# A change to a kernel

A Trainium2 kernel in raw Bass. Each change is traced through the code before it is run; then its result is given, and at the end why.

## The inputs

From the reference program:

~~~python
kernel_name = 'mk_xattn_seq_d2_seqx_r4_08a0d3'
~~~

The reference program's inputs, by name, type and shape:

~~~text
x: float32 [16, 512, 256]
ctx_768: float32 [16, 64, 192]
L0_xattn_Wqkv: float32 [256, 768]
L0_xattn_Wproj_sa: float32 [256, 256]
L0_xattn_bproj_sa: float32 [256]
L0_xattn_g1: float32 [256]
L0_xattn_b1: float32 [256]
L0_xattn_Wq_ca: float32 [256, 256]
L0_xattn_Wkv_ca: float32 [192, 512]
L0_xattn_Wproj_ca: float32 [256, 256]
L0_xattn_bproj_ca: float32 [256]
L0_xattn_g2: float32 [256]
L0_xattn_b2: float32 [256]
L0_xattn_Wff1: float32 [256, 1024]
L0_xattn_bff1: float32 [1024]
L0_xattn_Wff2: float32 [1024, 256]
L0_xattn_bff2: float32 [256]
L0_xattn_g3: float32 [256]
L0_xattn_b3: float32 [256]
L1_xattn_W_proj: float32 [192, 256]
L1_xattn_b_proj: float32 [256]
L1_xattn_g_state: float32 [256]
L1_xattn_beta_state: float32 [256]
L1_xattn_g_input: float32 [256]
L1_xattn_beta_input: float32 [256]
L1_xattn_g_out: float32 [256]
L1_xattn_beta_out: float32 [256]
L1_xattn_W_u: float32 [512, 256]
L1_xattn_b_u: float32 [256]
L1_xattn_W_r: float32 [512, 256]
L1_xattn_b_r: float32 [256]
L1_xattn_W_n: float32 [512, 256]
L1_xattn_b_n: float32 [256]
~~~

## The kernel

This version passes the check below. Parts that the changes do not touch are left out, as marked.

~~~python
import concourse.bass as bass
from concourse import mybir
from contextlib import ExitStack
def build(nc, x, ctx_768, l0_wqkv, l0_wproj_sa, l0_bproj_sa, l0_g1, l0_b1, l0_wq_ca, l0_wkv_ca, l0_wproj_ca,
          l0_bproj_ca, l0_g2, l0_b2, l0_wff1, l0_bff1, l0_wff2, l0_bff2, l0_g3, l0_b3, l1_w_proj, l1_b_proj,
          l1_g_state, l1_beta_state, l1_g_input, l1_beta_input, l1_g_out, l1_beta_out, l1_w_u, l1_b_u, l1_w_r,
          l1_b_r, l1_w_n, l1_b_n, out):
    f32 = mybir.dt.float32
    f32r = mybir.dt.float32r
    bf16 = mybir.dt.bfloat16
    ALU = mybir.AluOpType
    ACT = mybir.ActivationFunctionType
    AX = mybir.AxisListType
    B, T, D = x.shape
    C, DC = ctx_768.shape[1:]
    DFF = l0_wff1.shape[1]
    P = 128
    H = 16
    DH = D // H
    NT = T // P
    NF = D // P
    NFF = DFF // P
    NC = 2
    CK = [P, DC - P]
    HG = 4
    NG = H // HG
    NP = H // 2
    QW = 32
    EPS = 1e-5
    ATT_SCALE = float(DH) ** -0.5
    ROUTE_SCALE = float(D) ** -0.5
    MASKED = -1e30
    SA_K = 3 * DH
    SA_KM = SA_K + 2
    es = ExitStack()
    with es:
        def sb(name, shape, dt=f32):
            return es.enter_context(nc.sbuf_tensor(name, shape, dt))
        def sb_over(name, shape, dt, name2, shape2, dt2):
            with nc.sbuf_tensor(name, shape, dt) as first:
                pass
            return first, sb(name2, shape2, dt2)
# ... lines 43 to 55 left out
        COLS = ["g1", "b1", "g2", "b2", "g3", "b3", "g_state", "beta_state", "g_input", "beta_input",
# ... lines 57 to 68 left out
        def col(name, f):
            return cols[:, COLS.index(name), f:f + 1]
        ident = sb("ident", [P, P])
        halves_bf = sb("halves_bf", [P, 2, P], bf16)
        mask_bf = sb("mask_bf", [P, 2, P], bf16)
# ... lines 74 to 76 left out
        NORMS = ("ln1", "ln2", "ln3", "psn", "inn", "fin")
# ... lines 78 to 90 left out
        q_st = sb("q_st", [P, NP, T], f32r)
        k_st = sb("k_st", [P, NP, T], f32r)
# ... lines 93 to 103 left out
        gT_hi, probs = sb_over("gT_hi", [P, NFF, T], f32r, "probs", [P, 2, HG, T], f32)
        turned, packed = weighed_sb[:, 0], weighed_sb[:, 1]
        inv = sb("inv", [P, T // QW])
        attT = sb("attT", [P, NG // 2, T])
        ctx_sb = sb("ctx_sb", [P, DC])
        ctxT = sb("ctxT", [P, NC, P])
# ... lines 110 to 128 left out
        d_q = nc.dram_tensor("d_q", [2, D, T], f32, kind="Internal").ap()
        d_k = nc.dram_tensor("d_k", [2, D, T], f32, kind="Internal").ap()
        bank = [es.enter_context(nc.psum_tensor(f"bank{k}", [P, 512], f32)) for k in range(3)]
        acc = [es.enter_context(nc.psum_tensor("acc0", [P, 512], f32))]
        wide = [es.enter_context(nc.psum_tensor(f"wide{k}", [P, 2, 512], f32)) for k in range(2)]
        MAX_UNITS = []
        for qb in range(NT):
            per = T // ((qb + 1) * P)
            MAX_UNITS += [(qb, h, per) for h in range(0, H, 2 * per)]
        MAX_UNITS = [u for half in range(2) for u in MAX_UNITS if u[1] // (H // 2) == half]
        ST_UNITS = [(g, kb, pr) for g in range(NG) for kb in range(NT) for pr in range(2)]
        def steps_of(text):
            words = [w.split(".") for w in text.split()]
            return [(w[0][0], w[0][1:], int(w[1]) if len(w) > 1 else 0) for w in words]
        NS = NG * NT
        NMAX = len(MAX_UNITS)
        def attend(lo, hi):
            steps = []
            for st in range(lo, hi):
                if st >= 2:
                    steps += [("A", "pv", st - 2)]
                if st >= 2 and st % NT == 1:
                    steps += [("A", "norm", st // NT - 1)]
                steps += [("A", "st", st)] if st < NS else []
            return steps
        def maxes(lo, hi):
            return [("P", "max", u) for u in range(lo, hi)]
        ORDER = (
            steps_of("Aload_ctx Bproj.0 Bproj.1 Bln2_stat Bk2") + attend(0, 1) + steps_of("Fnew Ffin_stat") + attend(1, 2)
            + steps_of("Bln2_norm") + attend(2, 4) + steps_of("Ffin_norm")
            + steps_of("Bln2T Pload_p Bq2 Bv2") + attend(4, 5) + steps_of("Bmax2.0")
            + attend(5, 6) + steps_of("Bmax2.1") + attend(6, 7) + steps_of("Bmax2.2")
            + attend(7, 8) + steps_of("Bmax2.3 Bsplit2") + attend(8, 9) + steps_of("Pln1_stat")
            + attend(9, 10) + steps_of("Bnegm2 Pln1_norm") + attend(10, 11) + steps_of("Bst2.0 Bst2.1 Pln1T BtokT Pq Bpv2.0 Bpv2.1 Bst2.2 Bst2.3 Bnorm2.0 Bnorm2.1")
            + attend(11, 12) + steps_of("Bpv2.2 Bnorm2.2 Bpv2.3 Bnorm2.3")
            + attend(12, 13) + steps_of("Pk Pprepare.0 Pstack0") + attend(13, 14) + steps_of("Bproj2.0 Bproj2.1 Bln3_stat Aprepare.1") + attend(14, 15) + steps_of("Bln3_norm")
            + attend(15, 18) + steps_of("Pstack1 Pload_rest Btable_gelu Pv.0 Bln3T Pv.1 Bff1.0"))
        at = 0
        for f in range(1, NFF):
            hi = at + 2 * (f % 2) - (f == 7)
            ORDER += steps_of(f"Bff1.{f}") + maxes(at, hi)
            at = hi
        ORDER += steps_of("Btable_exp")
        for t in range(NT):
            hi = at + 1 + (t < NT - 1)
            ORDER += steps_of(f"Bff2.{t}") + maxes(at, hi)
            at = hi
        for text, more in (("BxT Bpsn_stat", 1), ("Broute", 2), ("Bpsn_norm Btok BrouteT", 0), ("BpsnT", 1),
                           ("Brouted Bra.0 Binn_stat", 1), ("Bra.1 Binn_norm", 1), ("BinnT Aload_x", 0), ("Brb.0", 1),
                           ("Brb.1", 1), ("Bu.0", 2), ("Psplit Bu.1 Pnegm", 0)):
            hi = min(at + more, NMAX)
            ORDER += steps_of(text) + maxes(at, hi)
            at = hi
        ORDER += steps_of("Bn.0 Bn.1 Abias_a Aready ActxT")
        ORDERS = {"fill1": (
            steps_of("Pload_p Aload_ctx Aload_x") + attend(0, 3) + steps_of("Pln1_stat") + attend(3, 4)
            + steps_of("Pln1_norm") + attend(4, 6) + steps_of("Pln1T Pq") + attend(6, 7) + steps_of("Pk") + attend(7, 8)
            + steps_of("Pstack0") + attend(8, 18) + steps_of("Pstack1 Aprepare.1 Pv.0 Pv.1") + maxes(0, NMAX)
            + steps_of("Psplit Pnegm Abias_a Aready ActxT"))}
        AHEAD = {"P": 3, "A": 2, "B": 1, "F": 0}
        PHASES = {"fill0": (-3, "P"), "fill1": (-2, "AP"), "fill2": (-1, "BAP"), "loop": (0, "FBAP"),
                  "drain0": (B - 3, "FBA"), "drain1": (B - 2, "FB"), "drain2": (B - 1, "F")}
        PHASES = {name: (j, [x for x in ORDERS.get(name, ORDER) if x[0] in stages])
                  for name, (j, stages) in PHASES.items()}
        BEFORE = {"fill0": [], "fill1": ["fill0"], "fill2": ["fill1"], "loop": ["fill2", "loop"],
                  "drain0": ["loop"], "drain1": ["drain0"], "drain2": ["drain1"]}
        PER, S = {}, {}
        def sem(name, per):
            PER[name] = per
            S[name] = es.enter_context(nc.semaphore(name))
        def n(name, b, c):
            j, off = b
            assert off * PER[name] + c > 0, "a wait for nothing"
            return j * PER[name] + (off * PER[name] + c)
        for ln in NORMS:
            sem(f"{ln}_var", NT + 1)
            sem(f"{ln}_rstd", 1)
            sem(f"{ln}_norm", NT)
        for name, per in [
            ("x_in", 16), ("x_res_in", 16), ("ctx_in", 32),
            ("h1", NF), ("h2", NF), ("h3", NF), ("psn_done", NF), ("inn_done", NF), ("xT_done", NF),
            ("q_hi_done", NF), ("k_hi_done", NF), ("q_lo_done", NF), ("k_lo_done", NF),
            ("q_hi_out", 16 * NF), ("q_lo_out", 16 * NF), ("k_hi_out", 16 * NF), ("k_lo_out", 16 * NF),
            ("q_stacked0", 16 * 6), ("k_stacked0", 16 * 6), ("q_stacked1", 16 * 6), ("k_stacked1", 16 * 6),
            ("v_done", 2), ("ctxT_done", 1), ("k2_done", 1), ("v2_done", 2),
            ("tokT_done", NF), ("tok_done", 1),
            ("max_done", len(MAX_UNITS)), ("nm_hi_done", 1), ("nm_lo_done", 1), ("nmT_done", 1),
            ("max_stacked", 64),
            ("exp_done", len(ST_UNITS)), ("pv_used", NG * NT),
            ("pv_turned", NG), ("sum_inv", NG), ("pv_divided", NG), ("att_done", NG // 2), ("x1_done", 2),
            ("q2_done", NF),
            ("max2_done", 2 * NT), ("nm2_hi_done", 1), ("nm2_lo_done", 1), ("nmT2_done", 1),
            ("exp2_done", NP // 2), ("pv2_turned", NG), ("sum2_inv", NG), ("pv2_divided", NG),
            ("att2_done", NG // 2), ("x2_done", 2),
            ("x_biased", 1), ("x1b_done", 1), ("x2b_done", 1), ("h3_hi_done", NF), ("h3_lo_done", NF),
            ("gelu_done", NFF), ("gelu_hi", NFF), ("gelu_lo", NFF), ("x3_done", NT),
            ("rmax_done", 1), ("rbias_done", 1), ("rexp_done", NT), ("rtotal_done", 1), ("rden_done", 1),
            ("routeT_done", 1), ("routed_done", NT), ("tr_done", NF), ("tu_done", NF), ("rp_done", NF),
            ("cand_done", NF), ("diff_done", NF), ("step_done", NF), ("new_done", NF), ("gained", 1),
            ("y_done", 1),
        ]:
            sem(name, per)
        sem("y_stored", 16)
        BANK_OF = {
            "ln1T": [(("ln1T", f), ("h1", f + 1)) for f in range(NF)],
            "q": [(("q", f), ("q_lo_done", f + 1)) for f in range(NF)],
            "k": [(("k", f), ("k_lo_done", f + 1)) for f in range(NF)],
# ... lines 236 to 251 left out
        }
        for g in range(NG):
            BANK_OF["pv2", g] = [(("pv2", g), ("pv2_turned", g + 1))]
        for i in range(2):
# ... lines 256 to 267 left out
        ACC_OF = {("pv", NT * g): [(("pv", g), ("pv_turned", g + 1))] for g in range(NG)}
        ACC_OF["ctxT", 0] = [(("ctxT", 0), ("ctxT_done", 1))]
        ACC_OF["ra", 0] = [(("r", 0), ("tr_done", 1))]
        WIDE_OF = {("max", u): [(("max", u), ("max_done", u + 1))] for u in range(len(MAX_UNITS))}
# ... lines 272 to 274 left out
        BY_STEPS = {("pv", g): ("pv_used", NT * (g + 1)) for g in range(NG)}
        PLACE = {}
        LAST = {}
        FILLS = {}
# ... lines 279 to 291 left out
        TILES = {"bank": bank, "acc": acc, "wide": wide}
        class Now:
            def __init__(self):
                self.phase, self.j = "fill0", 0
            def batch(self, stage):
                return self.j, min(PHASES[self.phase][0] + AHEAD[stage], B)
        def free(pe, now, b, use):
            ring, k, before, _ = PLACE[now.phase, use]
            if before is not None:
                stage, name, c = before
                pe.wait_ge(S[name], n(name, now.batch(stage), c))
            else:
                names = []
                for phase in BEFORE[now.phase]:
                    while (phase, ring, k) not in LAST and BEFORE[phase]:
                        phase = BEFORE[phase][0]
                    stage, name, _ = LAST.get((phase, ring, k), (None, None, 0))
                    if name is not None and name not in names:
                        names.append(name)
                        if now.phase != "loop" and now.batch(stage)[1] <= 0:
                            continue
                        pe.wait_ge(S[name], n(name, now.batch(stage), 0))
            return TILES[ring][k]
        def filled(now, use):
            ring, k, _, _ = PLACE[now.phase, use]
            return S[BY_STEPS[use][0]] if use in BY_STEPS else S[f"{ring}_full{k}"]
# ... lines 318 to 329 left out
        def outs_batch(now, b, use):
            if use == "q":
                return (b, 0) if now.phase != "fill0" else (None, 0)
            return b, 1
        def run(eng, now, steps):
            for phase, (_, order) in PHASES.items():
                now.phase = phase
                if phase == "loop":
                    for now.j in range(B - 3):
                        for stage, name, i in order:
                            if name in steps:
                                steps[name](now.batch(stage), i)
                    now.j = 0
                else:
                    for stage, name, i in order:
                        if name in steps:
                            steps[name](now.batch(stage), i)
        first_in = es.enter_context(nc.semaphore("first_in"))
        w_in = es.enter_context(nc.semaphore("w_in"))
        ff_in = es.enter_context(nc.semaphore("ff_in"))
        prepared = es.enter_context(nc.semaphore("prepared"))
        halved = es.enter_context(nc.semaphore("halved"))
        picked = es.enter_context(nc.semaphore("picked"))
        zeroed = es.enter_context(nc.semaphore("zeroed"))
        consts = es.enter_context(nc.semaphore("consts"))
        consts_dve = es.enter_context(nc.semaphore("consts_dve"))
        N_ZERO, N_CONST, N_CONST_DVE, N_PREPARED = 7, 3, 6, 5
        N_FIRST = 16 * (len(COLS) + 2)
        N_LOAD = 16 * (6 + 4 + 2 * NC + 2 * 2 * HG)
        block = es.enter_context(nc.Block())
# ... lines 360 to 362 left out
        def _(sp):
            loads = {first_in: 0, w_in: 0}
            def load(dst, src, arrived=w_in):
                loads[arrived] += 16
                sp.dma_start(dst, src).then_inc(arrived, 16)
# ... lines 368 to 396 left out
            def load_p(b, _):
                if now.phase == "fill0":
                    return
                if now.phase == "fill1":
                    sp.wait_ge(S["h1"], n("h1", b, 0))
                else:
                    sp.wait_ge(S["h2"], n("h2", now.batch("B"), NF))
                sp.dma_start(x_ln[:, :, :], x_v[b[0] + b[1]]).then_inc(S["x_in"], 16)
            def load_ctx(b, _):
                if now.phase != "fill1":
                    sp.wait_ge(S["ctxT_done"], n("ctxT_done", b, 0))
                for half in range(2):
                    sp.dma_start(ctx_sb[half * C:half * C + C, :], ctx_768[b[0] + b[1]]).then_inc(S["ctx_in"], 16)
            def load_x(b, _):
                if now.phase != "fill1":
                    sp.wait_ge(S["psn_norm"], n("psn_norm", b, 0))
                    sp.wait_ge(S["xT_done"], n("xT_done", b, 0))
                sp.dma_start(xs[:, :, :], x_v[b[0] + b[1]]).then_inc(S["x_res_in"], 16)
            def parts_out(b, name, dram):
                for f in range(NF):
                    for p, part in enumerate(("hi", "lo")):
                        src = (part_hi, part_lo)[p]
                        sp.wait_ge(S[f"{name}_{part}_done"], n(f"{name}_{part}_done", b, f + 1))
                        sp.dma_start(dram[p, f * P:f * P + P, :], src[:, f, :].bitcast(f32))\
                          .then_inc(S[f"{name}_{part}_out"], 16)
# ... lines 422 to 433 left out
            Q_SLOTS = (0, 0, 1)
            K_SLOTS = (1, 0, 0)
            def stack_half(half):
                def step(b, _):
                    if now.phase != "fill0":
                        sp.wait_ge(S["exp_done"], n("exp_done", b, (half - 1) * len(ST_UNITS) // 2))
                    stack(b, "q", half, d_q, Q_SLOTS, q_st)
                    stack(b, "k", half, d_k, K_SLOTS, k_st)
                return step
            def maxima(b, ready, done, dst, row_of):
                sp.wait_ge(S[ready], n(ready, b, 1))
                for part in range(4):
                    row = row_of(part)
                    sp.dma_start(dst[row:row + 1, :, :].bitcast(f32), nmT[part * NP:part * NP + NP, :].bitcast(f32))\
                      .then_inc(S[done], 16)
# ... lines 449 to 456 left out
        def _(pool):
# ... lines 458 to 463 left out
            pool.affine_select(out=ident[:, :], in_=ident[:, :], compare_op=ALU.not_equal, fill=1.0, base=0,
                               pattern=[[-1, P]], channel_multiplier=1).then_inc(consts, 1)
            for r in range(2):
                for h in range(2):
                    block = halves_bf[:, h, 64 * h:64 * h + 64]
                    pool.affine_select(out=block, in_=block, compare_op=ALU.not_equal, fill=1.0, base=-64 * r,
                                       pattern=[[-1, 64]], channel_multiplier=1).then_inc(halved, 1)
                    pool.wait_ge(halved, 2 * r + h + 1)
            pool.memset(mask_bf[:, 0, 64:P], MASKED).then_inc(consts, 1)
            for h in range(2):
                block = mask_bf[:, h, 64 * h:64 * h + 64]
                pool.affine_select(out=block, in_=block, compare_op=ALU.is_ge, fill=MASKED, base=-64,
                                   pattern=[[-1, 64]], channel_multiplier=1).then_inc(halved, 1)
                pool.wait_ge(halved, 5 + 3 * h)
                pool.memset(mask_bf[0:64, h, 64 * h:64 * h + 64], 0.0).then_inc(halved, 1)
                pool.wait_ge(halved, 6 + 3 * h)
                pool.affine_select(out=block, in_=block, compare_op=ALU.is_ge, fill=MASKED, base=0,
                                   pattern=[[-1, 64]], channel_multiplier=1).then_inc(halved, 1)
            pool.wait_ge(halved, 10)
            pool.affine_select(out=k2_ramp[:, :, :], in_=k2_ramp[:, :, :], compare_op=ALU.is_ge, fill=0.0, base=0,
                               pattern=[[-64, 2], [-DH, 4]], channel_multiplier=1).then_inc(picked, 1)
            pool.wait_ge(picked, 1)
            pool.affine_select(out=k2_ramp[:, :, :], in_=k2_ramp[:, :, :], compare_op=ALU.is_ge, fill=0.0,
                               base=DH - 1, pattern=[[64, 2], [DH, 4]], channel_multiplier=-1).then_inc(picked, 1)
            pool.wait_ge(picked, 2)
            pool.tensor_tensor(k2_rows[:, :], k2_ramp[:, 0, :], k2_ramp[:, 1, :], ALU.add).then_inc(picked, 1)
            for g in range(2):
                for a in range(2):
                    pool.affine_select(out=pick_cols[:, :, :], in_=pick_cols[:, :, :], compare_op=ALU.not_equal,
                                       fill=1.0, base=-(72 * g + H * a), pattern=[[-4, NF], [-1, 4]],
                                       channel_multiplier=1).then_inc(picked, 1)
                    pool.wait_ge(picked, 4 + 2 * g + a)
            pool.wait_ge(consts, N_CONST)
            now = Now()
            def root(ln):
                k = NORMS.index(ln)
                def step(b, _):
                    pool.wait_ge(S[f"{ln}_var"], n(f"{ln}_var", b, NT + 1))
                    pool.tensor_tensor(rstd_of[:, k, :], ve_of[:, k, :], neg_half[:, :], ALU.pow)\
                        .then_inc(S[f"{ln}_rstd"], 1)
                return step
            def bias(tile, row, ready, count, done):
                def step(b, _):
                    if now.phase == "fill1":
                        pool.wait_ge(w_in, N_LOAD)
                    pool.wait_ge(S[ready], n(ready, b, count))
                    for t in range(NT):
                        last = pool.tensor_tensor(tile[:, t, :], tile[:, t, :], row[:, :], ALU.add)
                    last.then_inc(S[done], 1)
                return step
            def finish(b, _):
                pool.wait_ge(S["fin_norm"], n("fin_norm", b, NT))
                for t in range(NT):
                    last = pool.tensor_tensor(y_sb[:, t, :], y_sb[:, t, :], gout_row[:, :], ALU.mult)
                last.then_inc(S["gained"], 1)
                pool.wait_ge(S["gained"], n("gained", b, 1))
                for t in range(NT):
                    last = pool.tensor_tensor(y_sb[:, t, :], y_sb[:, t, :], bout_row[:, :], ALU.add)
                last.then_inc(S["y_done"], 1)
                pool.wait_ge(S["y_done"], n("y_done", b, 1))
                pool.dma_start(out_v[b[0] + b[1]], y_sb[:, :, :]).then_inc(S["y_stored"], 16)
            run(pool, now, {**{f"{ln}_stat": root(ln) for ln in NORMS},
                            "bias_a": bias(xs, bproj_sa_row, "x_res_in", 16, "x_biased"),
                            "ln2_norm": bias(xs, bproj_ca_row, "ln2_norm", NT, "x1b_done"),
                            "ln3_norm": bias(xs, bff2_row, "ln3_norm", NT, "x2b_done"), "fin_norm": finish})
            pool.wait_ge(S["y_stored"], n("y_stored", (0, B), 0))
        @block.scalar
        def _(act):
            act.wait_ge(first_in, N_FIRST)
            act.wait_ge(consts_dve, N_CONST_DVE)
            act.wait_ge(consts, N_CONST)
            now = Now()
            def turned(use, dst, done, gain, bias):
                def step(b, _):
                    for f in range(NF):
                        ps = full(act, now, (use, f))
                        act.activation(dst[:, f, :], ps[:, :], ACT.Identity, scale=col(gain, f), bias=col(bias, f))\
                           .then_inc(S[done], 1)
                return step
            def turned_high(b, _):
                for f in range(NF):
                    ps = full(act, now, ("ln3T", f))
                    for dst, done in ((hT, "h3"), (h3_hi, "h3_hi_done")):
                        act.activation(dst[:, f, :], ps[:, :], ACT.Identity, scale=col("g3", f), bias=col("b3", f))\
                           .then_inc(S[done], 1)
            def high(use, before):
                def step(b, _):
                    for f in range(NF):
                        ps = full(act, now, (use, f))
                        ob, own = outs_batch(now, b, use)
                        if ob is not None and f == 0:
                            act.wait_ge(S[f"{before}_lo_done"], n(f"{before}_lo_done", ob, own * NF))
                            act.wait_ge(S[f"{before}_hi_out"], n(f"{before}_hi_out", ob, own * 16 * NF))
                        act.activation(part_hi[:, f, :], ps[:, :], ACT.Copy).then_inc(S[f"{use}_hi_done"], 1)
                return step
            def values(b, i):
                ps = full(act, now, ("v", i))
                for t in range(2):
                    last = act.activation(v_heads[:, 2 * i + t, :, 0:DH],
                                          ps[:, t * D:t * D + D].rearrange("p (h d) -> p h d", h=H), ACT.Copy)
                last.then_inc(S["v_done"], 1)
            def ctx_turned(b, _):
                ps = full(act, now, ("ctxT", 0))
                act.activation(ctxT[:, 0, :], ps[:, 0:P], ACT.Copy)
                act.activation(ctxT[0:CK[1], 1, :], ps[0:CK[1], P:2 * P], ACT.Copy).then_inc(S["ctxT_done"], 1)
            def queries2(b, _):
                for f in range(NF):
                    ps = full(act, now, ("q2", f))
                    act.activation(q2T[:, f, :], ps[:, :], ACT.Copy).then_inc(S["q2_done"], 1)
            def values2(b, _):
                ps = full(act, now, ("v2", 0))
                for e in range(2):
                    rows = slice(e * C, e * C + C)
                    act.activation(v_ca[rows, :, e * QW:e * QW + DH],
                                   ps[rows, 0:D].rearrange("p (t e d) -> p e t d", e=2, d=DH)[:, e], ACT.Copy)\
                       .then_inc(S["v2_done"], 1)
            def tokens_turned(b, _):
                ps = full(act, now, ("tokT", 0))
                for f in range(NF):
                    act.activation(tokT[:, f, :], ps[:, f * C:f * C + C], ACT.Identity, bias=col("btok", f))\
                       .then_inc(S["tokT_done"], 1)
            def maxima(use, dst, rows, done):
                def step(b, _):
                    ps = full(act, now, (use, 0))
                    act.activation(dst[:, :], ps[0:rows, :], ACT.Copy).then_inc(S[done], 1)
                return step
            def exps(b, st):
                kb = st % NT
                for pr in range(2):
                    ps = full(act, now, ("st", 2 * st + pr))
                    if st >= 2:
                        act.wait_ge(S["pv_used"], n("pv_used", b, st - 1))
                    act.activation(probs[:, st % 2, 2 * pr:2 * pr + 2, kb * P:T], ps[:, :, 0:T - kb * P], ACT.Exp,
                                   scale=ATT_SCALE).then_inc(S["exp_done"], 1)
            def exps2(b, u):
                ps = full(act, now, ("st2", u))
                if u == 0 and now.phase == "fill2":
                    act.wait_ge(prepared, N_PREPARED)
                elif u == 0:
                    act.wait_ge(S["y_stored"], n("y_stored", b, 0))
                act.activation(probs2[:, 2 * u:2 * u + 2, :], ps[:, :, :], ACT.Exp,
                               scale=ATT_SCALE).then_inc(S["exp2_done"], 1)
            def gelu(b, f):
                ps = full(act, now, ("ff1", f))
                if f >= 2:
                    act.wait_ge(S["gelu_lo"], n("gelu_lo", b, f - 1))
                act.activation(hidden_sb[:, f % 2, :], ps[:, :], ACT.Gelu, bias=bff1[:, f:f + 1])\
                   .then_inc(S["gelu_done"], 1)
                act.activation(gT_hi[:, f, :], ps[:, :], ACT.Gelu, bias=bff1[:, f:f + 1]).then_inc(S["gelu_hi"], 1)
            def table(function):
                def step(b, _):
                    act.activation(table_mark[:, :], neg_half[:, 0:1], function)
                return step
            def state_turned(b, _):
                for f in range(NF):
                    ps = full(act, now, ("xT", f))
                    act.activation(xT[:, f, :], ps[:, :], ACT.Copy).then_inc(S["xT_done"], 1)
            def route_exps(b, _):
                ps = full(act, now, ("route", 0))
                act.wait_ge(S["rbias_done"], n("rbias_done", b, 1))
                for t in range(NT):
                    act.activation(route[:, t, :], ps[:, t * C:t * C + C], ACT.Exp, bias=rmax[:, NT + t:NT + t + 1],
                                   scale=ROUTE_SCALE).then_inc(S["rexp_done"], 1)
            def route_turned(b, _):
                ps = full(act, now, ("routeT", 0))
                act.activation(routeT, ps[:, 0:2 * P].rearrange("p (i c) -> p i c", i=2), ACT.Copy)\
                   .then_inc(S["routeT_done"], 1)
            def routed_norm(b, _):
                act.wait_ge(S["rden_done"], n("rden_done", b, 1))
                for i in range(2):
                    ps = full(act, now, ("routed", i))
                    for t in (i, i + 2):
                        act.activation(routed[:, t, :], ps[:, (t // 2) * D:(t // 2) * D + D], ACT.Copy,
                                       scale=rden[:, NT + t:NT + t + 1]).then_inc(S["routed_done"], 1)
            def gate(i, use, dst, done):
                def step(b, f):
                    ps = full(act, now, (use, f))
                    act.activation(dst[:, f, :], ps[:, :], ACT.Tanh, scale=0.5, bias=half_bias[:, i, f:f + 1])\
                       .then_inc(S[done], 1)
                return step
            def candidate(b, f):
                ps = full(act, now, ("n", f))
                act.activation(cand[:, f, :], ps[:, :], ACT.Tanh, bias=col("b_n", f)).then_inc(S["cand_done"], 1)
# ... lines 647 to 660 left out
        def _(dve):
            dve.memset(k_st[:, :, :].bitcast(f32), 1.0).then_inc(consts_dve, 1)
            dve.wait_ge(zeroed, N_ZERO)
            dve.memset(v_heads[:, :, :, DH:DH + 1], 1.0).then_inc(consts_dve, 1)
# ... lines 665 to 675 left out
            def new_state(t):
                _, k, _, _ = PLACE[now.phase, ("new", t // 2)]
                return bank[k][:, (t % 2) * D:(t % 2) * D + D]
            def stat(ln, src, ready=None):
                k = NORMS.index(ln)
                stats, mv, ve = stats_of[:, k], mv_of[:, k], ve_of[:, k]
                def step(b, _):
# ... lines 683 to 689 left out
                    for t in range(NT):
                        dve.bn_aggr(mv[:, t, :], stats[:, t, :]).then_inc(S[f"{ln}_var"], 1)
                    dve.wait_ge(S[f"{ln}_var"], n(f"{ln}_var", b, NT))
                    dve.tensor_scalar(ve[:, :], mv[:, :, 1], EPS, None, ALU.add).then_inc(S[f"{ln}_var"], 1)
                return step
            def norm(ln, src, dst):
                k = NORMS.index(ln)
                mv, rstd = mv_of[:, k], rstd_of[:, k]
                def step(b, _):
                    dve.wait_ge(S[f"{ln}_rstd"], n(f"{ln}_rstd", b, 1))
                    for t in range(NT):
                        dve.tensor_scalar(dst[:, t, :], src(t), mv[:, t, 0:1], rstd[:, t:t + 1], ALU.subtract,
                                          ALU.mult)\
                           .then_inc(S[f"{ln}_norm"], 1)
                return step
            def low(use, outs):
                def step(b, _):
                    for f in range(NF):
                        dve.wait_ge(S[f"{use}_hi_done"], n(f"{use}_hi_done", b, f + 1))
                        ps = full(dve, now, (use, f))
                        ob, own = outs_batch(now, b, use)
                        if ob is not None and f == 0:
                            dve.wait_ge(S[outs], n(outs, ob, own * 16 * NF))
                        dve.tensor_tensor(part_lo[:, f, :], ps[:, :], part_hi[:, f, :].bitcast(f32), ALU.subtract)\
                           .then_inc(S[f"{use}_lo_done"], 1)
                return step
            def keys2(b, _):
                ps = full(dve, now, ("k2", 0))
                keys = ps[:, 0:NF * C].rearrange("p (f c) -> p f c", f=NF).unsqueeze(2).to_broadcast([P, NF, 4, C])
                rows = k2_rows[:, :].unsqueeze(1).unsqueeze(3).to_broadcast([P, NF, 4, C])
                dve.tensor_tensor(k2_diag[:, :, :, :], keys, rows, ALU.mult).then_inc(S["k2_done"], 1)
            def tokens(b, _):
                ps = full(dve, now, ("tok", 0))
                dve.tensor_tensor(tok[:, :], ps[:, 0:D], btok_row[:, :], ALU.add).then_inc(S["tok_done"], 1)
            def maximum(b, u):
                qb, h, per = MAX_UNITS[u]
                w = (qb + 1) * P
                ps = full(dve, now, ("max", u))
                dve.tensor_reduce(negm[:, qb, h:h + 2 * per].rearrange("p (m e) -> p e m", e=2),
                                  ps[:, :, 0:per * w].rearrange("p a (h w) -> p a h w", w=w), AX.X, ALU.max,
                                  negate=True).then_inc(S["max_done"], 1)
            def maximum2(b, t):
                for g in range(2):
                    ps = full(dve, now, ("max2", 2 * t + g))
                    dve.tensor_reduce(negm2[:, t, g * H // 2:(g + 1) * H // 2],
                                      ps[:, :].rearrange("p (h c) -> p h c", c=C), AX.X, ALU.max,
                                      negate=True).then_inc(S["max2_done"], 1)
            def split_max(src, parts, ready, count, hi_done, lo_done):
                def step(b, _):
                    dve.wait_ge(S[ready], n(ready, b, count))
                    dve.tensor_copy(parts(0), src).then_inc(S[hi_done], 1)
                    dve.wait_ge(S[hi_done], n(hi_done, b, 1))
                    dve.tensor_tensor(parts(1), src, parts(0).bitcast(f32), ALU.subtract).then_inc(S[lo_done], 1)
                return step
# ... lines 744 to 764 left out
            def residual(use, src, biased, done):
                def step(b, i):
                    if i == 0:
                        dve.wait_ge(S[biased], n(biased, b, 1))
                    ps = full(dve, now, (use, i))
                    dve.tensor_tensor(xs[:, 2 * i:2 * i + 2, :], ps[:, :].rearrange("p (t d) -> p t d", t=2),
                                      src[:, 2 * i:2 * i + 2, :], ALU.add).then_inc(S[done], 1)
                return step
            def hidden_residual(b, t):
                if t == 0:
                    dve.wait_ge(S["x2b_done"], n("x2b_done", b, 1))
                ps = full(dve, now, ("ff2", t))
                dve.tensor_tensor(xs[:, t, :], ps[:, 0:D], xs[:, t, :], ALU.add).then_inc(S["x3_done"], 1)
            def route_max(b, _):
                ps = full(dve, now, ("route", 0))
                dve.tensor_reduce(rmax[:, 0:NT], ps[:, 0:NT * C].rearrange("p (t c) -> p t c", t=NT), AX.X, ALU.max,
                                  negate=True).then_inc(S["rmax_done"], 1)
                dve.wait_ge(S["rmax_done"], n("rmax_done", b, 1))
                dve.tensor_scalar(rmax[:, NT:2 * NT], rmax[:, 0:NT], ROUTE_SCALE, None, ALU.mult)\
                   .then_inc(S["rbias_done"], 1)
            def route_sum(b, _):
                dve.wait_ge(S["rexp_done"], n("rexp_done", b, NT))
                dve.tensor_reduce(rden[:, 0:NT], route, AX.X, ALU.add).then_inc(S["rtotal_done"], 1)
                dve.wait_ge(S["rtotal_done"], n("rtotal_done", b, 1))
                dve.reciprocal(rden[:, NT:2 * NT], rden[:, 0:NT]).then_inc(S["rden_done"], 1)
            def reset(b, f):
                dve.wait_ge(S["tr_done"], n("tr_done", b, f + 1))
                dve.scalar_tensor_tensor(out=t_r[:, f, :], in0=t_r[:, f, :], scalar=1.0, in1=psnT[:, f, :],
                                         op0=ALU.add, op1=ALU.mult).then_inc(S["rp_done"], 1)
            def update(b, f):
                dve.wait_ge(S["cand_done"], n("cand_done", b, f + 1))
                dve.tensor_tensor(cand[:, f, :], cand[:, f, :], xT[:, f, :], ALU.subtract)\
                   .then_inc(S["diff_done"], 1)
                dve.wait_ge(S["diff_done"], n("diff_done", b, f + 1))
                dve.scalar_tensor_tensor(out=t_u[:, f, :], in0=t_u[:, f, :], scalar=1.0, in1=cand[:, f, :],
                                         op0=ALU.add, op1=ALU.mult).then_inc(S["step_done"], 1)
                dve.wait_ge(S["step_done"], n("step_done", b, f + 1))
                dve.scalar_tensor_tensor(out=cand[:, f, :], in0=t_u[:, f, :], scalar=0.5, in1=xT[:, f, :],
                                         op0=ALU.mult, op1=ALU.add).then_inc(S["new_done"], 1)
# ... lines 804 to 815 left out
            def h3_low(b, _):
                for f in range(NF):
                    dve.wait_ge(S["h3_hi_done"], n("h3_hi_done", b, f + 1))
                    dve.tensor_tensor(h3_lo[:, f, :], hT[:, f, :], h3_hi[:, f, :].bitcast(f32), ALU.subtract)\
                       .then_inc(S["h3_lo_done"], 1)
            def hidden_low(b, f):
                dve.wait_ge(S["gelu_hi"], n("gelu_hi", b, f + 1))
                dve.tensor_tensor(gT_lo[:, f, :], hidden_sb[:, f % 2, :], gT_hi[:, f, :].bitcast(f32), ALU.subtract)\
                   .then_inc(S["gelu_lo"], 1)
            def of(tile):
                return lambda t: tile[:, t, :]
# ... lines 827 to 851 left out
        def _(pe):
# ... lines 853 to 858 left out
            def turn(use, src, ready):
                def step(b, _):
                    for f in range(NF):
                        ps = free(pe, now, b, (use, f))
                        for t in range(NT):
                            if f == 0:
                                pe.wait_ge(S[ready], n(ready, b, t + 1))
                            last = pe.transpose(ps[:, t * P:t * P + P], src[:, t, f * P:f * P + P], ident[:, :])
                        last.then_inc(filled(now, (use, f)), 1)
                return step
            def project_T(use, w, at, rhs, ready):
                def step(b, _):
                    for f in range(NF):
                        ps = free(pe, now, b, (use, f))
                        for kt in range(NF):
                            pe.wait_ge(S[ready], n(ready, b, kt + 1))
                            last = pe.matmul(ps[:, :], w[:, kt, at + f * P:at + f * P + P], rhs[:, kt, :],
                                             start=(kt == 0), stop=(kt == NF - 1))
                        last.then_inc(filled(now, (use, f)), 1)
                return step
            def values(b, i):
                ps = free(pe, now, b, ("v", i))
                for t in (2 * i, 2 * i + 1):
                    for kt in range(NF):
                        last = pe.matmul(ps[:, (t % 2) * D:(t % 2) * D + D], hT_a[:, kt, t * P:t * P + P],
                                         wqkv[:, kt, 2 * D:3 * D], start=(kt == 0), stop=(kt == NF - 1))
                last.then_inc(filled(now, ("v", i)), 1)
            def ctx_turn(b, _):
                ps = free(pe, now, b, ("ctxT", 0))
                pe.wait_ge(S["ctx_in"], n("ctx_in", b, 32))
                for c in range(NC):
                    last = pe.transpose(ps[0:CK[c], c * P:c * P + P], ctx_sb[:, c * P:c * P + CK[c]], ident[:, :])
                last.then_inc(filled(now, ("ctxT", 0)), 1)
            def ctx_features(use, w):
                def step(b, _):
                    ps = free(pe, now, b, (use, 0))
                    pe.wait_ge(S["ctxT_done"], n("ctxT_done", b, 1))
                    for f in range(NF):
                        for c in range(NC):
                            last = pe.matmul(ps[:, f * C:f * C + C], w[0:CK[c], c, f * P:f * P + P],
                                             ctxT[0:CK[c], c, 0:C], start=(c == 0), stop=(c == NC - 1))
                    last.then_inc(filled(now, (use, 0)), 1)
                return step
            def ctx_rows(use, w, at):
                def step(b, _):
                    ps = free(pe, now, b, (use, 0))
                    for c in range(NC):
                        last = pe.matmul(ps[:, 0:D], ctxT[0:CK[c], c, :], w[0:CK[c], c, at:at + D],
                                         start=(c == 0), stop=(c == NC - 1))
                    last.then_inc(filled(now, (use, 0)), 1)
                return step
            def scores(b, u):
                if u % (len(MAX_UNITS) // 2) == 0:
                    for name in ("q_stacked", "k_stacked"):
                        name += str(2 * u // len(MAX_UNITS))
                        pe.wait_ge(S[name], n(name, b, PER[name]))
                qb, h0, per = MAX_UNITS[u]
                w = (qb + 1) * P
                ps = free(pe, now, b, ("max", u))
                for i in range(2 * per):
                    e, m, at = i % 2, (h0 + i) // 2, (i // 2) * w
                    pe.matmul(ps[:, e, at:at + w], q_st[64 * e:64 * e + SA_K, m, qb * P:qb * P + P],
                              k_st[64 * e:64 * e + SA_K, m, 0:w], start=(i < 2), stop=False)
                for s in range(2):
                    for e in range(2):
                        rows = slice(64 * e, 64 * e + 64)
                        diagonal = ps[:, e, 0:per * w].rearrange("p (h w) -> p h w", w=w)[:, :, qb * P + 64 * s:w]
                        last = pe.matmul(diagonal, halves_bf[rows, s, :],
                                         mask_bf[rows, s, 64 * s:P].unsqueeze(1).to_broadcast([64, per, P - 64 * s]),
                                         start=False, stop=(s == 1))
                last.then_inc(filled(now, ("max", u)), 1)
            def scores2(b, t):
                if t == 0:
                    pe.wait_ge(S["q2_done"], n("q2_done", b, NF))
                    pe.wait_ge(S["k2_done"], n("k2_done", b, 1))
                ps = [free(pe, now, b, ("max2", 2 * t + g)) for g in range(2)]
                for f in range(NF):
                    for g in range(2):
                        rows = slice(64 * g, 64 * g + 64)
                        last = pe.matmul(ps[g][:, f * 4 * C:f * 4 * C + 4 * C], q2T[rows, f, t * P:t * P + P],
                                         k2_diag[rows, f, :, :].rearrange("p i c -> p (i c)"), start=True, stop=True)
                        if f == NF - 1:
                            last.then_inc(filled(now, ("max2", 2 * t + g)), 1)
            def turn_max(use, src, rows, ready):
                def step(b, _):
                    ps = free(pe, now, b, (use, 0))
                    pe.wait_ge(S[ready], n(ready, b, 1))
                    for t in range(NT):
                        last = pe.transpose(ps[0:rows, t * P:t * P + P], src(t).bitcast(f32), ident[:, :])
                    last.then_inc(filled(now, (use, 0)), 1)
                return step
            def scores_T(b, st):
                g, kb = st // NT, st % NT
                if st == 0:
                    pe.wait_ge(S["max_stacked"], n("max_stacked", b, 64))
                for pr in range(2):
                    u = 2 * st + pr
                    ps = free(pe, now, b, ("st", u))
                    m = (HG * g + 2 * pr) // 2
                    for i in range(2):
                        pe.matmul(ps[:, i, 0:T - kb * P], k_st[64 * i:64 * i + SA_KM, m, kb * P:kb * P + P],
                                  q_st[64 * i:64 * i + SA_KM, m, kb * P:T], start=True, stop=False)
                    for s in range(2):
                        for i in range(2):
                            rows, cols_s = slice(64 * i, 64 * i + 64), slice(64 * s, 64 * s + 64)
                            last = pe.matmul(ps[:, i, cols_s], mask_bf[rows, s, :], halves_bf[rows, s, cols_s],
                                             start=False, stop=(s == 1))
                    last.then_inc(filled(now, ("st", u)), 1)
            def weigh(b, st):
                g, kb = st // NT, st % NT
                if st == 0:
                    pe.wait_ge(S["v_done"], n("v_done", b, 2))
                ps = free(pe, now, b, ("pv", g)) if kb == 0 else acc[0]
                pe.wait_ge(S["exp_done"], n("exp_done", b, 2 * st + 2))
                for j in range(HG):
                    last = pe.matmul(ps[j * QW:j * QW + QW, kb * P:T], v_sa[:, kb, (HG * g + j) * (DH + 1):(HG * g + j) * (DH + 1) + QW],
                                     probs[:, st % 2, j, kb * P:T], start=(kb == 0), stop=(kb == NT - 1))
                last.then_inc(S["pv_used"], 1)
            def scores2_T(b, u):
                if u == 0:
                    pe.wait_ge(S["nmT2_done"], n("nmT2_done", b, 1))
                ps = free(pe, now, b, ("st2", u))
                f, pair = u // 2, slice(2 * (u % 2), 2 * (u % 2) + 2)
                for g in range(2):
                    rows = slice(64 * g, 64 * g + 64)
                    pe.matmul(ps[:, g, :], k2_diag[rows, f, pair, :].rearrange("p i c -> p (i c)"), q2T[rows, f, :],
                              start=True, stop=False)
                for g in range(2):
                    rows = slice(64 * g, 64 * g + 64)
                    last = pe.matmul(ps[:, g, :], pick[rows, f, pair, :].rearrange("p i c -> p (i c)"),
                                     nmT_ca[rows, :], start=False, stop=True)
                last.then_inc(filled(now, ("st2", u)), 1)
            def weigh2(b, g):
                if g == 0:
                    pe.wait_ge(S["v2_done"], n("v2_done", b, 2))
                ps = free(pe, now, b, ("pv2", g))
                f = g // 2
                pe.wait_ge(S["exp2_done"], n("exp2_done", b, 2 * f + 2))
                for i in range(2):
                    last = pe.matmul(ps[i * 2 * QW:i * 2 * QW + 2 * QW, :], v_ca[:, 2 * g + i, :],
                                     probs2[:, 4 * f + 2 * i + g % 2, :], start=True, stop=True)
                last.then_inc(filled(now, ("pv2", g)), 1)
            def project_out(use, w, src, done):
                def step(b, i):
                    ps = free(pe, now, b, (use, i))
                    for t in (2 * i, 2 * i + 1):
                        for q in range(NG // 2):
                            if t == 0:
                                pe.wait_ge(S[done], n(done, b, q + 1))
                            last = pe.matmul(ps[:, (t % 2) * D:(t % 2) * D + D], src[:, q, t * P:t * P + P],
                                             w[:, q, :], start=(q == 0), stop=(q == NG // 2 - 1))
                    last.then_inc(filled(now, (use, i)), 1)
                return step
            def hidden(b, f):
                ps = free(pe, now, b, ("ff1", f))
                first = True
                for kt in range(NF):
                    cols_f = slice(f * P, f * P + P)
                    if f == 0:
                        pe.wait_ge(S["h3_hi_done"], n("h3_hi_done", b, kt + 1))
# ... lines 1019 to 1040 left out
            def ready(b, _):
                if now.phase == "fill1":
                    pe.wait_ge(w_in, N_LOAD)
                    pe.wait_ge(prepared, N_PREPARED)
            def route_scores(b, _):
                ps = free(pe, now, b, ("route", 0))
                pe.wait_ge(S["xT_done"], n("xT_done", b, NF))
                pe.wait_ge(S["tokT_done"], n("tokT_done", b, NF))
                for t in range(NT):
                    for kt in range(NF):
                        last = pe.matmul(ps[:, t * C:t * C + C], xT[:, kt, t * P:t * P + P], tokT[:, kt, :],
                                         start=(kt == 0), stop=(kt == NF - 1))
                last.then_inc(filled(now, ("route", 0)), 1)
            def route_turn(b, _):
                ps = free(pe, now, b, ("routeT", 0))
                pe.wait_ge(S["rexp_done"], n("rexp_done", b, NT))
                for i in range(2):
                    last = pe.transpose(ps[:, i * P:i * P + P],
                                        turned[:, 0, 2 * i * C:2 * i * C + 2 * C], ident[:, :])
                last.then_inc(filled(now, ("routeT", 0)), 1)
            def route_tokens(b, _):
                pe.wait_ge(S["routeT_done"], n("routeT_done", b, 1))
                pe.wait_ge(S["tok_done"], n("tok_done", b, 1))
                for i in range(2):
                    ps = free(pe, now, b, ("routed", i))
                    rows = slice(i * C, i * C + C)
                    for t in (i, i + 2):
                        last = pe.matmul(ps[:, (t // 2) * D:(t // 2) * D + D], routeT[rows, t // 2, :], tok[rows, :],
                                         start=True, stop=True)
                    last.then_inc(filled(now, ("routed", i)), 1)
            def gate(use, w, first, first_ready, kts, starts=True, ends=True):
                def step(b, f):
                    ring, k, _, _ = PLACE[now.phase, (use, f)]
# ... lines 1074 to 1112 left out
_OUTS = [((16, 512, 256), 'float32')]
def kernel(**inputs):
# ... lines 1115 to 1125 left out
    for name in names:
        a = _np.ascontiguousarray(inputs[name])
        arrays[f"in_{name}_dram"] = a
        args.append(nc.dram_tensor(f"in_{name}_dram", a.shape, _mybir.dt.from_np(a.dtype), kind="ExternalInput").ap())
    for i, (shape, dtype) in enumerate(_OUTS):
        dt = _mybir.dt.from_np(_np.dtype(dtype))
        args.append(nc.dram_tensor(f"out_{i}_dram", shape, dt, kind="ExternalOutput").ap())
# ... lines 1133 to 1136 left out
~~~

## The check

Each version is built for the chip and then run in the instruction-level simulator with its race detector on. The run must end, and the outputs must be finite and agree with the reference within bounds. A version can fail by a data race, a semaphore race, a deadlock, NaN or inf, wrong values, a read of memory that it has not written, or a refusal by the build. The simulator fills memory that was never written with NaN and refuses most reads of bytes that still belong to an earlier tile.

## Change 1, to the kernel above

~~~diff
--- before.py
+++ after.py
@@ -149,20 +149,20 @@
                     steps += [("A", "pv", st - 2)]
                 if st >= 2 and st % NT == 1:
                     steps += [("A", "norm", st // NT - 1)]
-                steps += [("A", "st", st)] if st < NS else []
+                steps += [("A", "st", st), ("A", "hide", st)] if st < NS else []
             return steps
         def maxes(lo, hi):
             return [("P", "max", u) for u in range(lo, hi)]
         ORDER = (
-            steps_of("Aload_ctx Bproj.0 Bproj.1 Bln2_stat Bk2") + attend(0, 1) + steps_of("Fnew Ffin_stat") + attend(1, 2)
-            + steps_of("Bln2_norm") + attend(2, 4) + steps_of("Ffin_norm")
-            + steps_of("Bln2T Pload_p Bq2 Bv2") + attend(4, 5) + steps_of("Bmax2.0")
-            + attend(5, 6) + steps_of("Bmax2.1") + attend(6, 7) + steps_of("Bmax2.2")
-            + attend(7, 8) + steps_of("Bmax2.3 Bsplit2") + attend(8, 9) + steps_of("Pln1_stat")
-            + attend(9, 10) + steps_of("Bnegm2 Pln1_norm") + attend(10, 11) + steps_of("Bst2.0 Bst2.1 Pln1T BtokT Pq Bpv2.0 Bpv2.1 Bst2.2 Bst2.3 Bnorm2.0 Bnorm2.1")
-            + attend(11, 12) + steps_of("Bpv2.2 Bnorm2.2 Bpv2.3 Bnorm2.3")
-            + attend(12, 13) + steps_of("Pk Pprepare.0 Pstack0") + attend(13, 14) + steps_of("Bproj2.0 Bproj2.1 Bln3_stat Aprepare.1") + attend(14, 15) + steps_of("Bln3_norm")
-            + attend(15, 18) + steps_of("Pstack1 Pload_rest Btable_gelu Pv.0 Bln3T Pv.1 Bff1.0"))
+            attend(0, 1) + steps_of("Aload_ctx Bproj.0 Bproj.1 Bln2_stat") + steps_of("Fnew") + attend(1, 2) + steps_of("Ffin_stat") + attend(2, 3)
+            + steps_of("Bln2_norm Bv2") + attend(3, 4) + steps_of("Ffin_norm")
+            + steps_of("Bln2T Pload_p Bk2 Bq2") + attend(4, 5) + steps_of("Bmax2.0 Bmax2.1")
+            + attend(5, 6) + steps_of("Bmax2.2 Bmax2.3 Bsplit2") + attend(6, 7) + steps_of("BtokT Pln1_stat")
+            + attend(7, 8) + steps_of("Bnegm2") + attend(8, 9) + steps_of("Pln1_norm Bst2.0 Bst2.1")
+            + attend(9, 10) + steps_of("Pln1T Bpv2.0 Bnorm2.0") + attend(10, 11) + steps_of("Pq Bpv2.1 Bnorm2.1") + attend(11, 12) + steps_of("Bst2.2 Bst2.3") + attend(12, 13)
+            + steps_of("Bpv2.2 Bnorm2.2 Bpv2.3 Bnorm2.3")
+            + attend(13, 14) + steps_of("Pk Pprepare.0 Pstack0") + attend(14, 15) + steps_of("Bproj2.0 Bproj2.1") + attend(15, 16) + steps_of("Bln3_stat Aprepare.1") + attend(16, 17) + steps_of("Bln3_norm Pstack1 Pload_rest Btable_gelu")
+            + attend(17, 18) + steps_of("Pv.0 Bln3T Pv.1 Bff1.0"))
         at = 0
         for f in range(1, NFF):
             hi = at + 2 * (f % 2) - (f == 7)
@@ -214,7 +214,7 @@
             ("tokT_done", NF), ("tok_done", 1),
             ("max_done", len(MAX_UNITS)), ("nm_hi_done", 1), ("nm_lo_done", 1), ("nmT_done", 1),
             ("max_stacked", 64),
-            ("exp_done", len(ST_UNITS)), ("pv_used", NG * NT),
+            ("exp_done", len(ST_UNITS)), ("hidden", NS), ("pv_used", NG * NT),
             ("pv_turned", NG), ("sum_inv", NG), ("pv_divided", NG), ("att_done", NG // 2), ("x1_done", 2),
             ("q2_done", NF),
             ("max2_done", 2 * NT), ("nm2_hi_done", 1), ("nm2_lo_done", 1), ("nmT2_done", 1),
@@ -522,7 +522,13 @@
                 last.then_inc(S["y_done"], 1)
                 pool.wait_ge(S["y_done"], n("y_done", b, 1))
                 pool.dma_start(out_v[b[0] + b[1]], y_sb[:, :, :]).then_inc(S["y_stored"], 16)
-            run(pool, now, {**{f"{ln}_stat": root(ln) for ln in NORMS},
+            def hide(b, st):
+                kb = st % NT
+                pool.wait_ge(S["exp_done"], n("exp_done", b, 2 * st + 2))
+                block = probs[:, st % 2, :, kb * P:kb * P + P]
+                pool.affine_select(out=block, in_=block, compare_op=ALU.is_ge, fill=0.0, base=0,
+                                   pattern=[[0, HG], [1, P]], channel_multiplier=-1).then_inc(S["hidden"], 1)
+            run(pool, now, {"hide": hide, **{f"{ln}_stat": root(ln) for ln in NORMS},
                             "bias_a": bias(xs, bproj_sa_row, "x_res_in", 16, "x_biased"),
                             "ln2_norm": bias(xs, bproj_ca_row, "ln2_norm", NT, "x1b_done"),
                             "ln3_norm": bias(xs, bff2_row, "ln3_norm", NT, "x2b_done"), "fin_norm": finish})
@@ -956,20 +962,15 @@
                     ps = free(pe, now, b, ("st", u))
                     m = (HG * g + 2 * pr) // 2
                     for i in range(2):
-                        pe.matmul(ps[:, i, 0:T - kb * P], k_st[64 * i:64 * i + SA_KM, m, kb * P:kb * P + P],
-                                  q_st[64 * i:64 * i + SA_KM, m, kb * P:T], start=True, stop=False)
-                    for s in range(2):
-                        for i in range(2):
-                            rows, cols_s = slice(64 * i, 64 * i + 64), slice(64 * s, 64 * s + 64)
-                            last = pe.matmul(ps[:, i, cols_s], mask_bf[rows, s, :], halves_bf[rows, s, cols_s],
-                                             start=False, stop=(s == 1))
+                        last = pe.matmul(ps[:, i, 0:T - kb * P], k_st[64 * i:64 * i + SA_KM, m, kb * P:kb * P + P],
+                                         q_st[64 * i:64 * i + SA_KM, m, kb * P:T], start=True, stop=True)
                     last.then_inc(filled(now, ("st", u)), 1)
             def weigh(b, st):
                 g, kb = st // NT, st % NT
                 if st == 0:
                     pe.wait_ge(S["v_done"], n("v_done", b, 2))
                 ps = free(pe, now, b, ("pv", g)) if kb == 0 else acc[0]
-                pe.wait_ge(S["exp_done"], n("exp_done", b, 2 * st + 2))
+                pe.wait_ge(S["hidden"], n("hidden", b, st + 1))
                 for j in range(HG):
                     last = pe.matmul(ps[j * QW:j * QW + QW, kb * P:T], v_sa[:, kb, (HG * g + j) * (DH + 1):(HG * g + j) * (DH + 1) + QW],
                                      probs[:, st % 2, j, kb * P:T], start=(kb == 0), stop=(kb == NT - 1))
~~~

### Trace

1. The diff, hunk by hunk.
 - `attend` gains `("A", "hide", st)` after each `st`. `ORDER` is rewritten: `attend(0, 1)` comes first, `Bv2` moves ahead of `Bk2`, and `Bk2` moves to `Bln2T Pload_p Bk2 Bq2`. The `BtokT`, `Pln1_*`, `Bst2`, `Bpv2` and `Bnorm2` steps also move.
 - A new semaphore `hidden` has `NS` increments a batch.
 - Pool gains `hide`, an in-place `affine_select` on `probs`.
 - `scores_T` loses its mask matmuls, and its score matmul takes `stop=True`. `weigh` waits on `hidden` in place of `exp_done`.

2. Mask geometry. `probs[:, st % 2, j, q]` has keys on partitions and queries on the free axis: `scores_T` has `k_st` stationary, so the output partition is the key. The pattern `[[0, HG], [1, P]]` with `channel_multiplier=-1` gives q - p, and `is_ge` keeps q >= p. For p=5, q=4 the value is -1 and 0 is filled; for q=5 the value is kept. The block is the diagonal one, `kb * P:kb * P + P`, and columns below `kb * P` are never written or read. The causal rule is right. The operand is f32 in SBUF, which Pool can reach.

3. Can an unmasked exponent spoil anything? Future keys now reach `Exp` with a row maximum that covers only allowed keys. The difference is scaled by 0.25 with head size 16. Even a very large value in the masked triangle is replaced by a select, not multiplied by zero. No path to the output is seen.

4. Are the two score matmuls right without the mask group? `ps[:, i, ...]` for i=0 and 1 lie in separate 2 KiB banks of `wide`, so each `start=True` clears only its own bank. `last` is the i=1 matmul, and the Trainium skill states that matmuls complete in program order, so one increment covers both.

5. The `hidden` counts. `hide(st)` increments once, 16 a batch. `weigh(st)` waits for st+1: 1 for st=0, 8 for st=7, 16 for st=15. `hide(st)` waits for `exp_done` 2*st+2, that is 2, 16 and 32. `exps(st)` from st=2 waits for `pv_used` st-1, so slot st%2 is rewritten only after `weigh(st-2)`, which itself followed `hide(st-2)`. Every wait names an earlier step of `attend`, so no cycle arises. One engine makes all the increments. `gT_hi` shares bytes with `probs`, but `Bff1.0` still follows `pv 15` on the PE queue.

6. The moved banks. The bank ring has three tiles; v2 is not among the printed `ACC_OF` keys, so it is taken to be on the bank ring (its `BANK_OF` line is left out). In `ORDER`, `proj.0`, `proj.1`, `new` (two banks) and then `v2` come before `Ffin_norm`. By rotation v2 takes `proj.1`'s bank, released by `x1_done`, while the two `new` banks stay held. `Bln2T` follows `Ffin_norm`. The allocation lines are left out, but nothing printed forces a wait on a later step.

7. Cross-attention steps. `pv2.0` and `pv2.1` need `exp2_done` 2, given by `st2.0` and `st2.1`, which are earlier. `pv2.2` needs 4, and `st2.2`, `st2.3` are earlier. `max2` needs `k2_done` and `q2_done`; both steps precede it. `Bst2.0` still follows `Ffin_norm`, so the `y_stored` wait is met by an earlier step. `Pstack0` waits for 16 exps and `Pstack1` for 32, both placed after those steps.

8. `Bv2` ahead of `Bk2`: who orders `ctxT`? `ctx_features` has `pe.wait_ge(S["ctxT_done"], n("ctxT_done", b, 1))`; `ctx_rows`, which makes v2, has no such line. In the old order `Bk2` came first on PE and its wait covered `Bv2`. Now `ctx_rows` reads `ctxT[0:CK[c], c, :]` before any `Bk2` or `BtokT`. Does another PE wait stand in?

9. In `loop`, `fill2` and `drain0` stage A is present. `attend(2, 3)` precedes `Bv2` and contains `pv 0`, whose `free` on the single `acc` tile finds no earlier use in the phase. The last use in the preceding phase is `ActxT`, so it waits for `ctxT_done` at `n(..., batch("A"), 0)`. A is one batch ahead of B, so that count covers B's batch. For B=16, in the loop at j=0, A is batch 2 and the wait is 2, covering batches 0 and 1; B is batch 1. These phases close.

10. `drain1` is `(B - 2, "FB")`: offset 14, B stage at batch 15, F at 14, no stage A. All `attend` steps vanish, so `pv 0` and its `free` on `acc` vanish too. The PE steps up to v2 are `Bproj.0`, `Bproj.1`, `Fnew`, `Bv2`. The data for batch 15 was written by `ctx_turned` in `drain0`, whose order ends `Bn.0 Bn.1 Abias_a Aready ActxT`.

11. Can any wait before `Bv2` in `drain1` imply that ACT's copy into `ctxT` finished?
 - `project_out` waits for `att_done`, from batch 15's attention in `drain0`, before `ActxT`.
 - The bank `free` waits name consumers of the last `drain0` bank uses; the latest on ACT is `cand_done`, made by `candidate`, which ACT runs before `ctx_turned`.
 - `x1_done` comes from DVE `residual`, which waits for `x_biased` from Pool, not for `ctxT_done`.
 - `Fnew` (lines left out) depends on the DVE `new_done` chain: `update` waits for `cand_done`, again before `ctx_turned`.
 - ACT has no step between `ActxT` and v2 in `drain1` on which another engine waits.
 An increment on an earlier ACT instruction says nothing about a later one.

12. Hence in `drain1` PE reads `ctxT` in the v2 matmuls with no ordering after the ACT writes `act.activation(ctxT[:, 0, :], ...)` and `ctxT[0:CK[1], 1, :]`. PE itself issued the transposes, but it waits only later, in `Bk2` after `Bln2T`. The Trainium skill says that engines run in parallel and synchronise only through semaphores. In time the copy probably lands before the read, so the values may well be right; the detector judges by order, not by luck.

13. Weighing. Masking, `hidden`, slot reuse and accumulation flags all close. The unordered read of `ctxT` in the drain exists on every schedule, because every covering wait sits after it. No other printed fault comes earlier. The forecast is a data race on `ctxT` between ACT's write and PE's v2 read in `drain1`, resting on the left-out `new_turn` and bank lines holding no wait on `ctxT_done`.

Verdict before the run: it fails with a data race (chance of passing: 14 in 100).

### Result

The version failed with a data race.

~~~text
RaceCondition: Single-core race (core 0)
READ(ctxT) without proper synchronization with prior op WRITE(ctxT) which is Activation instruction #1559, but this READ is only synchronized with Activation instructions through #1558.
Prior Instruction I-5747 : ACT Activation wait:S[acc_full0]>=31 out=[dt.float32@ctxT_set:[[256, 128], [1, 128]]] in=[dt.float32@acc0_set:[[512, 128], [1, 128]], 0, 1, 0] func=ActivationFunctionType.Copy 
Current Instruction I-24254 :  PE Matmult wait:S[x1_done]>=32 out=[dt.float32@bank1_set:[[512, 128], [1, 256]]] in=[dt.float32@wkv_ca_set+256:[[1024, 128], [1, 256]], dt.float32@ctxT_set:[[256, 128], [1, 128]]] start_tensor_calc=True stop_tensor_calc=False tile_size=(128, 128) tile_position=(0, 0) 
~~~

## Trying a fix

Steps 8 to 12 found this: ACT #1559 is `ctx_turned`'s first copy (I-5747), PE I-24254 the v2 matmul in `ctx_rows`. Its `x1_done` wait orders ACT only through #1558. `ctx_rows` itself must wait for `ctxT_done`; that keeps the new order.

~~~diff
--- before.py
+++ after.py
@@ -909,4 +909,5 @@
                 def step(b, _):
                     ps = free(pe, now, b, (use, 0))
+                    pe.wait_ge(S["ctxT_done"], n("ctxT_done", b, 1))
                     for c in range(NC):
                         last = pe.matmul(ps[:, 0:D], ctxT[0:CK[c], c, :], w[0:CK[c], c, at:at + D],
~~~

In `drain1` batch 15 asks for `ctxT_done` at 16, reached by the second copy of `ctx_turned` in `drain0`. That copy needs only earlier PE work, so no deadlock follows, and no later increment can precede the wait, since PE must first issue the next transposes. No memory is added. The remaining risk is a second fault in `drain1` or `drain2`, or wrong values, which the stop hid; the printed waits there close. Chance of passing: 90 in 100.

The patched version passed the check.

The pass confirms that the wait cures the fault in the simulator, with the reordering and `hide` kept; the patched version was not run on a chip. PE may now stand at v2 until the copy lands. "must wait" is too strong: by the code, `Bk2` ahead of `Bv2` would order the read too, giving up part of the move. "needs only earlier PE work" leaves out a wait: the copy waits for PE, but `ctx_turn` waits in turn for `ctx_in`. That load stands earlier in `ORDER`, so no deadlock follows.

## Why change 1 failed

A read needs a wait of its own engine, direct or through other engines, that covers the other engine's write. The detector applies that rule, and the Trainium skill agrees: engines run in parallel and only semaphores order them. Before the change, `Bk2` stood ahead of `Bv2` on PE, and its wait covered both. A chip has the hazard too, although the work between may hide it (not run).

The trace in hindsight. Steps 8 to 11 decided it, and they hold. Step 6 guessed that v2 sits on the bank ring in proj.1's bank; the message bears it out with `bank1_set` and the `x1_done` wait. Step 11 rested on left-out `new_turn` and bank lines; "synchronized with Activation instructions through #1558" confirms that no wait there covered the copy. The patched version keeps `hide`, the unmasked scores and all the moved steps, v2's early place included, and its pass bears out what steps 2 to 7 conclude, for the simulator only.

To carry over. When steps are reordered on one engine, check which step's wait silently covered a later reader of the same buffer, and repeat the check in each phase, since the stage that supplies a substitute wait may be absent from a fill or a drain.
